# A change to a kernel

A Trainium2 kernel in raw Bass. Each change is traced through the code before it is run; then its result is given, and at the end why.

## The inputs

The reference program's inputs, by name, type and shape:

~~~text
x: float32 [2, 256, 512]
ctx_4096: float32 [2, 512, 512]
mask_BxSxS2_ff0: float32 [2, 256, 512]
g_xattn: float32 [4]
g_ffn: float32 [4]
L0_xattn_x1_scale: float32 [1]
L0_xattn_x1_zp: float32 [1]
L0_xattn_x2_scale: float32 [1]
L0_xattn_x2_zp: float32 [1]
L0_ffn_W_org: float32 [512, 512]
L0_ffn_lora_down: float32 [8, 512, 64]
L0_ffn_lora_up: float32 [8, 64, 512]
L0_ffn_lora_keys: float32 [8, 128]
L0_ffn_Wq: float32 [128, 512]
L1_xattn_Wq: float32 [512, 4096]
L1_xattn_Wk: float32 [512, 1024]
L1_xattn_Wv: float32 [512, 1024]
L1_xattn_Wo: float32 [4096, 512]
L1_xattn_q_norm_w: float32 [128]
L1_xattn_k_norm_w: float32 [128]
L1_ffn_c1_w: float32 [16, 512]
L1_ffn_c2_w: float32 [1792, 16]
L1_ffn_w1: float32 [1792, 512]
L1_ffn_w2t: float32 [1792, 512]
L2_xattn_wq: float32 [512, 4096]
L2_xattn_wk: float32 [512, 1024]
L2_xattn_wv: float32 [512, 1024]
L2_xattn_wo: float32 [4096, 512]
L2_ffn_W: float32 [512, 512]
L2_ffn_b: float32 [512]
L2_ffn_A: float32 [4, 8, 512]
L2_ffn_Bm: float32 [4, 512, 8]
L2_ffn_Wr: float32 [4, 512]
L3_xattn_Wq: float32 [1536, 512]
L3_xattn_Wk: float32 [384, 512]
L3_xattn_Wv: float32 [384, 512]
L3_xattn_Wo: float32 [512, 1536]
L3_ffn_gate_w: float32 [513, 3]
L3_ffn_gate_b: float32 [3]
L3_ffn_w1: float32 [3, 512, 512]
L3_ffn_b1: float32 [3, 512]
L3_ffn_w2: float32 [3, 512, 512]
L3_ffn_b2: float32 [3, 512]
~~~

## The kernel

This version passes the check below. Parts that the changes do not touch are left out, as marked.

~~~python
from contextlib import ExitStack
import numpy as np
import concourse.bass as bass
from concourse import mybir
F32 = mybir.dt.float32
BF16 = mybir.dt.bfloat16
ALU = mybir.AluOpType
ACT = mybir.ActivationFunctionType
AX = mybir.AxisListType
P = 128
D = 512
DC = D // P
# ... lines 13 to 25 left out
class Chain:
    def __init__(self, eng, sem):
        self.eng, self.sem, self.n = eng, sem, 0
    def __call__(self, ins):
        self.n += 1
        ins.then_inc(self.sem, 1)
        self.eng.wait_ge(self.sem, self.n)
# ... lines 33 to 40 left out
        self.xT = [self.sb(f"x_normed_T_{part}", [P, DC, TOK], BF16) for part in ("hi", "lo")]
        self.ctxT = [self.sb(f"context_T_{part}", [P, DC, NB * SC], BF16) for part in ("hi", "lo")]
        self.qkv_raw = self.sb("round_weights", [P, DC * (2 + GROUP) * P])
        self.qkv = [self.sb(f"round_weights_{part}", [P, DC * (2 + GROUP) * P], BF16) for part in ("hi", "lo")]
# ... lines 45 to 60 left out
class LayerNorm:
    def __init__(self, core, turn=True):
        self.c, self.n, self.turns = core, core.norms, core.turns
        core.norms, core.turns = core.norms + 1, core.turns + turn
        if self.n == 0:
            core.ln_sems = [core.sem(f"ln_{s}") for s in (
                "stats_done", "rstd_done", "normed", "turned", "hi_done", "lo_done")]
        self.stats_done, self.rstd_done, self.normed, self.turned, self.hi_done, self.lo_done = core.ln_sems
    def wait_stats(self, eng, k):
        eng.wait_ge(self.stats_done, 2 * NT * self.n + k)
    def wait_rstd(self, eng, k):
        eng.wait_ge(self.rstd_done, 2 * self.n + k)
    def wait_normed(self, eng, k):
        eng.wait_ge(self.normed, NT * self.n + k)
    def wait_turned(self, eng, k):
        eng.wait_ge(self.turned, DC * self.turns + k)
    def wait_hi(self, eng, k):
        eng.wait_ge(self.hi_done, DC * self.turns + k)
    def wait_lo(self, eng, k):
        eng.wait_ge(self.lo_done, DC * self.turns + k)
    def vector_norm(self, dve):
# ... lines 82 to 89 left out
        for t in range(NT):
            dve.tensor_scalar(c.xn[:, t, :], c.x[:, t, :], c.meanvar[:, t, 0:1], c.rstd[:, t:t + 1],
                              ALU.subtract, ALU.mult).then_inc(self.normed, 1)
# ... lines 93 to 98 left out
    def tensor_turn(self, pe):
        c = self.c
        for d in range(DC):
            for t in range(NT):
                if d == 0:
                    self.wait_normed(pe, t + 1)
                last = pe.transpose(c.bank(d, P, at=t * P), c.xn[:, t, d * P:(d + 1) * P], c.ident[:])
            last.then_inc(self.turned, 1)
    def scalar_hi(self, act):
        c = self.c
        for d in range(DC):
            self.wait_turned(act, d + 1)
            act.activation(c.xT[0][:, d, :], c.bank(d), ACT.Copy).then_inc(self.hi_done, 1)
    def vector_lo(self, dve):
        c = self.c
        for d in range(DC):
            self.wait_hi(dve, d + 1)
            dve.tensor_tensor(c.xT[1][:, d, :], c.bank(d), c.xT[0][:, d, :], ALU.subtract)\
               .then_inc(self.lo_done, 1)
    def wait_parts(self, eng):
        self.wait_hi(eng, DC)
        self.wait_lo(eng, DC)
def setup_and_quant_product(nc, core, a):
    c = core
    KT = SC // P
    ln = LayerNorm(c, turn=False)
# ... lines 125 to 132 left out
    with ExitStack() as st:
# ... lines 134 to 150 left out
        with nc.Block() as block:
# ... lines 152 to 159 left out
            def _(pool):
# ... lines 161 to 169 left out
                ln.gpsimd(pool)
                for d in range(DC):
                    pool.wait_ge(ctxT_hi, d + 1)
                    pool.tensor_tensor(c.ctxT[1][:, d, :], ctxT_raw[:, d, :], c.ctxT[0][:, d, :],
                                       ALU.subtract).then_inc(ctxT_lo, 1)
# ... lines 175 to 186 left out
            def _(dve):
                link = Chain(dve, q_chain)
                dve.wait_ge(loaded_x, 16)
                ln.vector_norm(dve)
# ... lines 191 to 196 left out
                for t in range(NT):
                    ln.wait_normed(dve, t + 1)
# ... lines 199 to 245 left out
class Attention:
# ... lines 247 to 251 left out
    def __init__(self, core, tag, gate, heads, hd, latents, w_qkv, norm=False, rope=False, mask=False):
# ... lines 253 to 261 left out
        if norm:
            self.jobs = [("Q0", 0, 0), ("Q1", 1, 0), ("K0", 2, 0), ("K1", 3, 0), ("N", 4, 1), ("R0", 6, 0),
                         ("R1", 6, 1), ("V0", 7, 0), ("V1", 7, 1)]
        elif rope:
            self.jobs = [("K0", 0, 0), ("Q0", 2, 0), ("Q1", 4, 0), ("V0", 6, 0)]
        else:
            self.jobs = [("K0", 0, 0), ("Q0", 1, 0), ("K1", 2, 0), ("Q1", 3, 0), ("V0", 6, 0), ("V1", 7, 0)]
        names = self.names = [j[0] for j in self.jobs]
        self.order = "QKV" if norm else "KQV"
        self.by = {"raw": [n[0] == "V" or (n[0] in "KQ" and not rope) for n in names], "act": [n != "N" for n in names],
# ... lines 272 to 277 left out
        signals = {
            "qkv_loaded": 16 * G, "wo_loaded": 16 * G, "extra_loaded": 16 * (2 * norm + 4 * rope + mask),
            "qkv_hi": 3 * G, "qkv_lo": 3 * G, "wo_hi": 4 * G, "wo_lo": 4 * G,
            "job_made": 2 * G * J, "job_raw": 2 * G * self.total["raw"], "job_act": 2 * G * self.total["act"], "job_dve": 2 * G * self.total["dve"],
# ... lines 282 to 286 left out
        self.before, found = {}, []
# ... lines 288 to 296 left out
    def need(self, eng, sem, g, per, more):
        if isinstance(g, int):
            if per * g + more > 0:
                eng.wait_ge(sem, self.before[sem.name] + per * g + more)
        else:
            assert per + more > 0
            eng.wait_ge(sem, g * per + (more + self.before[sem.name]))
# ... lines 304 to 319 left out
    def raw(self, ahead, j):
        return self.job_sb[(ahead * self.total["raw"] + self.count("raw", j)) % 2]
# ... lines 322 to 328 left out
    def job_cols(self, name):
        return {"K0": (0, SC), "K1": (SC, self.NK), "Q0": (0, 2), "Q1": (2, 4), "R0": (0, SC),
# ... lines 331 to 353 left out
    def wait_bank7(self, pe, g, last):
# ... lines 355 to 361 left out
        if not self.by["raw"][j]:
            self.need(pe, self.job_dve, g, *self.through("dve", ahead, j))
        else:
            self.need(pe, self.job_raw, g, *self.through("raw", ahead, j))
    def pe_job(self, pe, g, ahead, j, name, last7):
        c, b = self.c, ahead % 2
        HD = self.HD
# ... lines 369 to 378 left out
        if name[0] == "K":
            lo, hi = self.job_cols(name)
            src = c.ctxT if name == "K0" else c.xT
            base = b * SC if name == "K0" else b * SQ
# ... lines 383 to 424 left out
    def pe_slot(self, pe, g, s, live):
        c, U = self.c, self.UNITS
        HD = self.HD
# ... lines 428 to 481 left out
    def piece_cols(self, part):
        HD = self.HD
# ... lines 484 to 497 left out
    def act_raw(self, act, g, ahead, j, name):
        if not self.by["raw"][j]:
# ... lines 500 to 505 left out
        lo, hi = self.job_cols(name)
        n, parts = {"K": (hi - lo, self.HD), "Q": (BANK, self.HD), "V": ((hi - lo) * self.HD, P)}[name[0]]
        act.activation(self.raw(ahead, j)[0:parts, 0:n], self.c.bank(self.job_bank(j), n, parts), ACT.Copy).then_inc(self.job_raw, 1)
    def act_job(self, act, g, ahead, j, name):
# ... lines 510 to 522 left out
        else:
            raw = self.raw(ahead, j)
            self.need(act, self.job_raw, g, *self.through("raw", ahead, j))
            if name[0] == "K":
                lo, hi = self.job_cols(name)
                if self.norm:
                    act.activation(self.k_sq[0][:, lo:hi], raw[:, 0:hi - lo], ACT.Square)
                    last = act.activation(self.k_sq[1][:, lo:hi], raw[:, 0:hi - lo], ACT.Square)
                else:
                    last = act.activation(self.kT[b][0][0:HD, lo:hi], raw[0:HD, 0:hi - lo], ACT.Copy)
            elif name[0] == "Q":
                if self.norm:
                    lo, hi = self.job_cols(name)
                    act.activation(self.target(name, b, 0), raw[:], ACT.Copy, scale=self.qw[:, 0:1])
                    act.activation(self.q_sq[0][:, lo * SQ:hi * SQ], raw[:], ACT.Square)
                    last = act.activation(self.q_sq[1][:, lo * SQ:hi * SQ], raw[:], ACT.Square)
                else:
                    last = act.activation(self.target(name, b, 0), raw[0:HD, :], ACT.Copy)
            else:
                lo, hi = self.job_cols(name)
                last = act.activation(self.target(name, b, 0), raw[:, 0:(hi - lo) * HD], ACT.Copy)
        last.then_inc(self.job_act, 1)
    def target(self, name, b, part):
        lo, hi = self.job_cols(name)
# ... lines 547 to 562 left out
    def act_slot(self, act, g, s, live):
        c, U, HD = self.c, self.UNITS, self.HD
        if live:
# ... lines 566 to 568 left out
            E = self.E[s % 4]
# ... lines 570 to 605 left out
    def dve_job(self, dve, g, ahead, j, name, part=None):
# ... lines 607 to 611 left out
        if name == "N":
# ... lines 613 to 622 left out
            last = dve.tensor_tensor(self.r_parts[1][:], self.r[:, 0:self.KB], self.r_parts[0][:], ALU.subtract)
# ... lines 624 to 637 left out
        elif name[0] == "K":
            lo, hi = self.job_cols(name)
            self.need(dve, self.job_raw, g, *self.through("raw", ahead, j))
            self.need(dve, self.job_pool, g, *self.through("pool", ahead - 1, self.names.index("R1")))
            last = dve.tensor_scalar(self.k_raw[:, lo:hi], self.raw(ahead, j)[:, 0:hi - lo], self.kw[:, 0:1], None,
                                     ALU.mult)
        else:
            self.need(dve, self.job_act, g, *act_counts)
            last = dve.scalar_tensor_tensor(self.target(name, b, 1), self.raw(ahead, j)[:], self.qw[:, 0:1],
                                            self.target(name, b, 0), ALU.mult, ALU.subtract)
        last.then_inc(self.job_dve, 1)
    def dve_turned(self, dve, g, s, i):
        U, u = self.UNITS, s - self.LAG
        if self.has(g, U, u):
# ... lines 652 to 655 left out
            dve.tensor_tensor(self.pT[q % 2][1][:, blocks, h * P:(h + 1) * P],
                              self.c.bank(4 + m % 2, self.PER * P).rearrange("p (k q) -> p k q", q=P),
                              self.pT[q % 2][0][:, blocks, h * P:(h + 1) * P],
                              ALU.subtract).then_inc(self.pT_lo, 1)
    def dve_slot(self, dve, g, s, live):
# ... lines 661 to 695 left out
        if (s - self.WO + 1) % 4 == 0 and self.has(g, 4, q):
            self.need(dve, self.o_hi, g, 4, q + 1)
            dve.tensor_tensor(self.oT[q % 2][1][0:HD, :], c.bank(6, BANK, HD), self.oT[q % 2][0][0:HD, :],
                              ALU.subtract).then_inc(self.o_lo, 1)
# ... lines 700 to 713 left out
    def pool_split_qkv(self, pool, g, more, part):
        cols = self.piece_cols(part)
        self.need(pool, self.qkv_hi, g, 3, 3 * more + part + 1)
        pool.tensor_tensor(self.qkv[1][:, :, cols], self.qkv_raw[:, :, cols], self.qkv[0][:, :, cols],
                           ALU.subtract).then_inc(self.qkv_lo, 1)
    def pool_job(self, pool, g, ahead, j, name):
# ... lines 720 to 738 left out
        else:
            lo, hi = self.job_cols(name)
            n, parts = {"K": (hi - lo, HD), "Q": (BANK, HD), "V": ((hi - lo) * HD, P)}[name[0]]
            src = self.raw(ahead, j)[0:parts, 0:n]
        self.need(pool, self.job_act, g, *self.through("act", ahead, j))
        low, high = dst or (self.target(name, b, 1), self.target(name, b, 0))
        pool.tensor_tensor(low, src, high, ALU.subtract).then_inc(self.job_pool, 1)
    def pool_slot(self, pool, g, s, live):
        for j, name, ahead in self.slot_jobs(g, s, 0):
            self.pool_job(pool, g, ahead, j, name)
        if live and 7 <= s < 7 + GROUP:
            h = s - 7
            self.need(pool, self.wo_hi, g, 4, h + 1)
            pool.tensor_tensor(self.wo[1][0:self.HD, h, :], self.wo_raw[0:self.HD, h, :],
                               self.wo[0][0:self.HD, h, :], ALU.subtract).then_inc(self.wo_lo, 1)
# ... lines 754 to 757 left out
    def rounds(self, eng, slot):
        for s in range(self.UNITS):
            slot(eng, 0, s, True)
        with eng.Fori(1, self.G - 1) as g:
            for s in range(self.UNITS):
                slot(eng, g, s, True)
        for s in range(self.UNITS):
            slot(eng, self.G - 1, s, True)
        for s in range(self.LAST):
            slot(eng, self.G, s, False)
# ... lines 768 to 773 left out
            self.act_split_qkv(act, 0, 0, part)
    def first_lo(self, pool):
        for part in range(3):
            self.pool_split_qkv(pool, 0, 0, part)
    def run(self, w_o, extra):
        c, HD, ln = self.c, self.HD, LayerNorm(self.c)
        with ExitStack() as st:
            sb = lambda name, shape, dt=F32: c.sb(f"{self.tag}_{name}", shape, dt, st)
            pair = lambda name, shape: [sb(f"{name}_{p}", shape, BF16) for p in ("hi", "lo")]
            self.wo_raw, self.wo = sb("wo_raw", [P, GROUP, D]), pair("wo", [P, GROUP, D])
            self.kT = [pair(f"kT{b}", [P, self.NK]) for b in range(NB)]
            self.qT = [pair(f"qT{b}", [P, GROUP, SQ]) for b in range(NB)]
            self.v = [pair(f"v{b}", [P, self.KB, HD]) for b in range(NB)]
            self.job_sb = [sb(f"job{i}", [P, BANK]) for i in range(2)]
            self.E = [sb(f"probs{i}", [P, self.NK]) for i in range(4)]
            self.pT = [pair(f"pT{i}", [P, self.KB, GROUP * P]) for i in range(2)]
            self.oT = [pair(f"oT{i}", [P, GROUP * P]) for i in range(2)]
            self.top, self.bias, self.sums, self.recip = (
                sb(n, [P, self.UNITS]) for n in ("score_max", "exp_bias", "exp_sums", "exp_recip"))
            loads = []
            if self.norm:
                self.k_sq, self.q_sq = ([sb(n, [P, w])] + pair(n, [P, w]) for n, w in (
                    ("k_sq", self.NK), ("q_sq", GROUP * SQ)))
                self.k_raw, self.r_parts = sb("k_raw", [P, self.NK]), pair("inv_rms", [P, self.KB])
                self.ms, self.r = sb("mean_sq", [P, self.KB + 8]), sb("inv_rms", [P, self.KB + 8])
                self.q_scale = [sb(f"q_scale{b}", [P, 8]) for b in range(NB)]
                self.q_scale_neg = [sb(f"q_scale_neg{b}", [P, 8]) for b in range(NB)]
                self.qw, self.kw = sb("q_norm_w", [P, 1]), sb("k_norm_w", [P, 1])
                loads = [(self.qw, "qw"), (self.kw, "kw")]
            if self.rope:
                self.rot, self.rot2 = ([sb(f"{n}{i}", [P, BANK]) for i in range(2)] for n in ("rot", "rot_swap"))
                self.k_cos, self.k_sin, self.q_cos, self.q_sin = (
                    sb(n, [P, BANK]) for n in ("k_cos", "k_sin", "q_cos", "q_sin"))
                loads = [(self.k_cos, "k_cos"), (self.k_sin, "k_sin"), (self.q_cos, "q_cos"), (self.q_sin, "q_sin")]
            if self.mask:
                self.mask_sb = sb("mask", [P, NT, self.NK])
                loads.append((self.mask_sb, "mask"))
            WQKV, WO = DC * self.W, GROUP * D
            with c.nc.Block() as block:
                @block.sync
                def _(sp):
                    def load_wo(at):
                        sp.dma_start(self.wo_raw[0:HD].rearrange("p h n -> p (h n)"), w_o[:, at])\
                          .then_inc(self.wo_loaded, 16)
                    for dst, name in loads:
                        sp.dma_start(dst[:], extra[name]).then_inc(self.extra_loaded, 16)
                    self.load_qkv(sp, slice(WQKV, 2 * WQKV))
                    load_wo(slice(0, WO))
                    with sp.Fori(1, self.G - 1) as g:
                        self.need(sp, self.qkv_lo, g, 3, 3)
                        self.load_qkv(sp, bass.ds(g * WQKV + WQKV, WQKV))
                        self.need(sp, self.wo_lo, g, 4, 0)
                        load_wo(bass.ds(g * WO, WO))
                    self.need(sp, self.wo_lo, self.G - 1, 4, 0)
                    load_wo(slice((self.G - 1) * WO, self.G * WO))
                @block.gpsimd
                def _(pool):
                    ln.gpsimd(pool)
                    for j, (name, *_) in enumerate(self.jobs):
                        self.pool_job(pool, 0, 0, j, name)
                    self.rounds(pool, self.pool_slot)
                @block.scalar
                def _(act):
                    ln.scalar_hi(act)
                    if loads:
                        self.need(act, self.extra_loaded, 0, 0, 16 * len(loads))
                    for j, (name, *_) in enumerate(self.jobs):
                        self.act_raw(act, 0, 0, j, name)
                        self.act_job(act, 0, 0, j, name)
                    self.rounds(act, self.act_slot)
                @block.vector
                def _(dve):
                    ln.vector_norm(dve)
                    ln.vector_lo(dve)
                    if loads:
                        self.need(dve, self.extra_loaded, 0, 0, 16 * len(loads))
                    for j, (name, *_) in enumerate(self.jobs):
                        self.dve_job(dve, 0, 0, j, name, 0)
                        if name == "N":
                            self.dve_job(dve, 0, 0, j, name, 1)
# ... lines 854 to 864 stand in the diff
        self.c, self.tag, self.st, self.items = core, tag, st, []
        self.hi_done, self.lo_done = core.sem(f"{tag}_w_hi"), core.sem(f"{tag}_w_lo")
    def add(self, name, shape, raw=None):
        if raw is None:
            raw = self.c.sb(f"{self.tag}_{name}_raw", shape, F32, self.st)
        hi, lo = (self.c.sb(f"{self.tag}_{name}_{p}", shape, BF16, self.st) for p in ("hi", "lo"))
        self.items.append((raw, hi, lo, self.c.sem(f"{self.tag}_{name}_loaded")))
        return raw, [hi, lo]
    def load(self, sp, i, src):
        sp.dma_start(self.items[i][0][:], src).then_inc(self.items[i][3], 16)
    def scalar_hi(self, act, i):
        raw, hi, _, loaded = self.items[i]
        act.wait_ge(loaded, 16)
        act.activation(hi[:], raw[:], ACT.Copy).then_inc(self.hi_done, 1)
    def low(self, eng, i):
        raw, hi, lo, _ = self.items[i]
        eng.wait_ge(self.hi_done, i + 1)
        eng.tensor_tensor(lo[:], raw[:], hi[:], ALU.subtract).then_inc(self.lo_done, 1)
    def wait(self, pe, i):
        pe.wait_ge(self.hi_done, i + 1)
        pe.wait_ge(self.lo_done, i + 1)
def lora_experts(nc, core, a, after):
    c, E, R, K = core, 8, 64, 128
    ln = LayerNorm(c)
    S = lambda n: c.sem(f"l0f_{n}")
    small, mean_done, chain_sem, q_done, q_rep, score_done, bias_done, exp_done, coef_done = (S(n) for n in (
        "small_loaded", "mean_done", "chain", "q_done", "q_repeated", "scores_done", "bias_done", "exp_done",
        "coef_done"))
    h_done, h_scaled, h_hi, h_lo, out_done, x_done = (S(n) for n in (
        "h_done", "h_scaled", "h_hi", "h_lo", "out_done", "x_done"))
    with ExitStack() as st:
        w = Pieces(c, "l0f", st)
        _, down = w.add("down", [P, DC, E * R])
        _, worg = w.add("worg", [P, DC, D])
        _, up = w.add("up", [P, E * R // P, D])
        sb = lambda name, shape, dt=F32: c.sb(f"l0f_{name}", shape, dt, st)
        wq, keys = sb("wq", [P, DC, K]), sb("keys", [K, E])
        xm, q_all, coef = sb("x_mean", [P, DC, NB]), sb("q_all", [K, NB, P]), sb("coef", [P, NB, E])
        top, bias, sums, rec = (sb(n, [P, NB]) for n in ("top", "bias", "sums", "recip"))
        rowc = sb("row_coef", [P, NB, E * R // P])
        hf = sb("h_float", [P, E * R // P, TOK])
        hT = [sb(f"h_{p}", [P, E * R // P, TOK], BF16) for p in ("hi", "lo")]
        M = E * R // P
        with nc.Block() as block:
            @block.sync
            def _(sp):
                w.load(sp, 0, a["l0_down"])
                sp.dma_start(wq[:], a["l0_wq"]).then_inc(small, 16)
                sp.dma_start(keys[:], a["l0_keys"]).then_inc(small, 16)
                w.load(sp, 1, a["l0_worg"])
                w.load(sp, 2, a["l0_up"])
                after.first_load(sp)
            @block.gpsimd
            def _(pool):
                ln.gpsimd(pool)
                for i in range(3):
                    w.low(pool, i)
                for m in range(M):
                    pool.wait_ge(h_hi, m + 1)
                    pool.tensor_tensor(hT[1][:, m, :], hf[:, m, :], hT[0][:, m, :], ALU.subtract).then_inc(h_lo, 1)
                after.first_lo(pool)
            @block.scalar
            def _(act):
                w.scalar_hi(act, 0)
                ln.scalar_hi(act)
                for i in (1, 2):
                    w.scalar_hi(act, i)
                for b in range(NB):
                    act.wait_ge(bias_done, 1)
                    act.activation(coef[:, b, :], c.bank(5, E, at=b * E), ACT.Exp, bias=bias[:, b:b + 1],
                                   scale=float(K) ** -0.5, accum_out=sums[:, b:b + 1]).then_inc(exp_done, 1)
                for m in range(M):
                    act.wait_ge(h_scaled, m + 1)
                    act.activation(hT[0][:, m, :], hf[:, m, :], ACT.Copy).then_inc(h_hi, 1)
                after.first_hi(act)
            @block.vector
            def _(dve):
                link = Chain(dve, chain_sem)
                ln.vector_norm(dve)
                ln.vector_lo(dve)
                for d in range(DC):
                    dve.reduce_sum(xm[:, d, :], c.bank(d).rearrange("p (b s) -> p b s", b=NB), AX.X)\
                       .then_inc(mean_done, 1)
                dve.wait_ge(q_done, 1)
                for b in range(NB):
                    dve.tensor_scalar(q_all[:, b, :], c.bank(4, 1, at=b).to_broadcast([K, P]), 1.0 / SQ, None,
                                      ALU.mult).then_inc(q_rep, 1)
                dve.wait_ge(score_done, 1)
                link(dve.reduce_max(top[:], c.bank(5, NB * E).rearrange("p (b e) -> p b e", b=NB), AX.X))
                dve.tensor_scalar(bias[:], top[:], -float(K) ** -0.5, None, ALU.mult).then_inc(bias_done, 1)
                dve.wait_ge(exp_done, NB)
                link(dve.reciprocal(rec[:], sums[:]))
                link(dve.tensor_tensor(coef[:], coef[:], rec[:].unsqueeze(2).to_broadcast([P, NB, E]), ALU.mult))
                dve.tensor_copy(rowc[0:R], coef[0:R, :, 0:E:2]).then_inc(coef_done, 1)
                dve.tensor_copy(rowc[R:P], coef[R:P, :, 1:E:2]).then_inc(coef_done, 1)
                dve.wait_ge(coef_done, 2)
                for m in range(M):
                    dve.wait_ge(h_done, m + 1)
                    for b in range(NB):
                        last = dve.tensor_scalar(hf[:, m, b * SQ:(b + 1) * SQ], c.bank(m, SQ, at=b * SQ),
                                                 rowc[:, b, m:m + 1], None, ALU.mult)
                    last.then_inc(h_scaled, 1)
                for t in range(NT):
                    dve.wait_ge(out_done, t + 1)
                    dve.scalar_tensor_tensor(c.x[:, t, :], c.bank(4 + t), c.gates[:, 1:2], c.x[:, t, :],
                                             ALU.mult, ALU.add).then_inc(x_done, 1)
            @block.tensor
            def _(pe):
                ln.tensor_turn(pe)
                ln.wait_parts(pe)
                pe.wait_ge(mean_done, DC)
                pe.wait_ge(small, 32)
                for d in range(DC):
                    last = pe.matmul(c.bank(4, NB), wq[:, d, :], xm[:, d, :], start=d == 0, stop=d == DC - 1)
                last.then_inc(q_done, 1)
                w.wait(pe, 0)
                for m in range(M):
                    for d in range(DC):
                        last = three(pe, c.bank(m), [v[:, d, m * P:(m + 1) * P] for v in down],
                                     [v[:, d, :] for v in c.xT], d == 0, d == DC - 1)
                    last.then_inc(h_done, 1)
                    if m == 0:
                        pe.wait_ge(q_rep, NB)
                        for b in range(NB):
                            last = pe.matmul(c.bank(5, E, at=b * E), q_all[:, b, :], keys[:], start=True, stop=True)
                        last.then_inc(score_done, 1)
                pe.wait_ge(coef_done, 2)
                w.wait(pe, 1)
                for t in range(NT):
                    for d in range(DC):
                        three(pe, c.bank(4 + t), [v[:, d, t * P:(t + 1) * P] for v in c.xT],
                              [v[:, d, :] for v in worg], d == 0, False)
                w.wait(pe, 2)
                pe.wait_ge(h_lo, M)
                for t in range(NT):
                    for m in range(M):
                        last = three(pe, c.bank(4 + t), [v[:, m, t * P:(t + 1) * P] for v in hT],
                                     [v[:, m, :] for v in up], False, m == M - 1)
                    last.then_inc(out_done, 1)
def sparse_rows(nc, core, a, after):
    c, F, SP_, RANK = core, 1792, 32, 16
    BL, M = F // SP_, F // P
    ln = LayerNorm(c)
    S = lambda n: c.sem(f"l1f_{n}")
    small, zeroed, xf_done, u_done, u_saved, inter_done, chain_sem, eq_done, key_done, mask_done = (S(n) for n in (
        "small_loaded", "zeroed", "x_float_done", "u_done", "u_saved", "inter_done", "chain", "eq_done",
        "key_done", "mask_done"))
    mT_done, h_done, h_saved, h_masked, h_hi, h_lo, out_used, out_done, x_done = (S(n) for n in (
        "mask_turned", "h_done", "h_saved", "h_masked", "h_hi", "h_lo", "out_used", "out_done", "x_done"))
    with ExitStack() as st:
        w = Pieces(c, "l1f", st)
        sb = lambda name, shape, dt=F32: c.sb(f"l1f_{name}", shape, dt, st)
        w1_raw = sb("w1_raw", [P, DC * F])
        w1 = [w.add(f"w1_{d}", [P, F], w1_raw[:, d * F:(d + 1) * F])[1] for d in range(DC)]
        h_all = w1_raw[:].rearrange("p (m t) -> p m t", t=TOK)
        w2_raw = sb("w2_raw", [P, M // 2, D])
        w2 = [w.add(f"w2_{i}", [P, M // 2, D], w2_raw)[1] for i in range(2)]
        c1, c2 = sb("c1", [P, DC, P]), sb("c2", [P, F])
        u = sb("u", [P, TOK])
        mx, eq, key = sb("block_max", [P, BL]), sb("at_max", [P, BL, SP_], BF16), sb("key", [P, BL, SP_], BF16)
        key_max, rev = sb("key_max", [P, BL], BF16), sb("place_value", [P, SP_])
        mask = sb("chosen", [P, NT, F], BF16)
        hf = [sb(f"h_float{i}", [P, TOK]) for i in range(2)]
        hT = [[sb(f"h{i}_{p}", [P, TOK], BF16) for p in ("hi", "lo")] for i in range(2)]
        inter = c.ps[:, 0:F].rearrange("p (n s) -> p n s", s=SP_)
        with nc.Block() as block:
            @block.sync
            def _(sp):
                sp.wait_ge(zeroed, 2)
                sp.dma_start(c1[:, :, 0:RANK], a["l1_c1"]).then_inc(small, 16)
                sp.dma_start(c2[0:RANK, :], a["l1_c2"]).then_inc(small, 16)
# ... lines 1036 to 1046 stand in the diff
                pool.memset(c2[:], 0.0).then_inc(zeroed, 1)
                ln.gpsimd(pool)
                for i in (0, 2, DC, DC + 1):
                    w.low(pool, i)
                after.first_lo(pool)
                for m in range(M):
                    pool.wait_ge(h_hi, m + 1)
                    pool.tensor_tensor(hT[m % 2][1][:], hf[m % 2][:], hT[m % 2][0][:], ALU.subtract).then_inc(h_lo, 1)
            @block.scalar
            def _(act):
                ln.scalar_hi(act)
                for d in range(DC):
                    ln.wait_lo(act, d + 1)
                    act.activation(c.xn[:, d, :], c.bank(d), ACT.Copy).then_inc(xf_done, 1)
# ... lines 1061 to 1074 stand in the diff
                    if m >= 2:
                        act.wait_ge(out_used, m - 1)
                    act.activation(hT[m % 2][0][:], hf[m % 2][:], ACT.Copy).then_inc(h_hi, 1)
            @block.vector
            def _(dve):
                link = Chain(dve, chain_sem)
                ln.vector_norm(dve)
                ln.vector_lo(dve)
                for i in (1, 3):
                    w.low(dve, i)
                dve.wait_ge(small, 48)
                for t in range(NT):
                    dve.wait_ge(inter_done, t + 1)
                    link(dve.reduce_max(mx[:], inter, AX.X))
                    dve.tensor_tensor(eq[:], inter, mx[:].unsqueeze(2).to_broadcast([P, BL, SP_]),
                                      ALU.is_equal).then_inc(eq_done, 1)
                    dve.wait_ge(eq_done, t + 1)
                    link(dve.tensor_tensor(key[:], eq[:], rev[:].unsqueeze(1).to_broadcast([P, BL, SP_]), ALU.mult))
                    link(dve.reduce_max(key_max[:], key[:], AX.X))
                    dve.tensor_tensor(mask[:, t, :].rearrange("p (n s) -> p n s", s=SP_), key[:],
                                      key_max[:].unsqueeze(2).to_broadcast([P, BL, SP_]), ALU.is_equal)\
                       .then_inc(mask_done, 1)
                for m in range(M):
                    dve.wait_ge(h_saved, m + 1)
                    dve.wait_ge(mT_done, m + 1)
                    if m >= 2:
                        dve.wait_ge(h_lo, m - 1)
                    dve.tensor_tensor(hf[m % 2][:], h_all[:, m, :], c.bank(m % 2), ALU.mult).then_inc(h_masked, 1)
                for t in range(NT):
                    dve.wait_ge(out_done, t + 1)
                    dve.scalar_tensor_tensor(c.x[:, t, :], c.bank(4 + t), c.gates[:, 3:4], c.x[:, t, :],
                                             ALU.mult, ALU.add).then_inc(x_done, 1)
            @block.tensor
            def _(pe):
                ln.tensor_turn(pe)
                pe.wait_ge(small, 48)
                for d in range(DC):
                    pe.wait_ge(xf_done, d + 1)
                    last = pe.matmul(c.bank(4), c1[:, d, :], c.xn[:, d, :], start=d == 0, stop=d == DC - 1)
                last.then_inc(u_done, 1)
                pe.wait_ge(u_saved, 1)
                for t in range(NT):
                    if t:
                        pe.wait_ge(eq_done, t)
                    for n in range(0, F, BANK):
                        last = pe.matmul(c.ps[:, n:min(n + BANK, F)], u[:, t * P:(t + 1) * P],
                                         c2[:, n:min(n + BANK, F)], start=True, stop=True)
                    last.then_inc(inter_done, 1)
                    w.wait(pe, DC - 1)
                    for m in range(max(4 * t - 2, 0), 4 * t + 2):
                        if m >= 2:
                            pe.wait_ge(h_saved, m - 1)
                        for d in range(DC):
                            last = three(pe, c.bank(6 + m % 2), [v[:, m * P:(m + 1) * P] for v in w1[d]],
                                         [v[:, d, :] for v in c.xT], d == 0, d == DC - 1)
                        last.then_inc(h_done, 1)
                def turn_choices(m):
                    if m >= 2:
                        pe.wait_ge(h_masked, m - 1)
                    for t in range(NT):
                        if m == 0:
                            pe.wait_ge(mask_done, t + 1)
                        last = pe.matmul(c.bank(m % 2, P, at=t * P), mask[:, t, m * P:(m + 1) * P], c.ident16[:],
                                         start=True, stop=True)
                    last.then_inc(mT_done, 1)
                pe.wait_ge(eq_done, NT)
                turn_choices(0)
                turn_choices(1)
                pe.wait_ge(h_saved, M)
                w.wait(pe, DC + 1)
                for m in range(M):
                    if m + 2 < M:
                        turn_choices(m + 2)
                    pe.wait_ge(h_lo, m + 1)
                    for t in range(NT):
                        last = three(pe, c.bank(4 + t), [v[:, t * P:(t + 1) * P] for v in hT[m % 2]],
                                     [v[:, m % (M // 2), :] for v in w2[m // (M // 2)]], m == 0, m == M - 1)
                        if m == M - 1:
                            last.then_inc(out_done, 1)
                    if m < M - 1:
                        last.then_inc(out_used, 1)
def gated_lora(nc, core, a, after):
    c, E, R = core, 4, 8
    G = E * R + E
    ln = LayerNorm(c)
    S = lambda n: c.sem(f"l2f_{n}")
    small, zeroed, ga_done, chain_sem, sub_done, exp_done, gp_done, gp_turned, gp_hi, gp_lo, out_done, x_done = (
        S(n) for n in ("small_loaded", "zeroed", "proj_done", "chain", "sub_done", "exp_done", "mix_done",
                       "mix_turned", "mix_hi", "mix_lo", "out_done", "x_done"))
    with ExitStack() as st:
        w = Pieces(c, "l2f", st)
        _, ar = w.add("a_wr", [P, DC, G])
        _, wt = w.add("w", [P, DC, D])
        bm_raw, bm = w.add("bm", [P, D])
        sb = lambda name, shape, dt=F32: c.sb(f"l2f_{name}", shape, dt, st)
        bias = sb("bias", [P, D])
        top, sums = sb("top", [P, NT]), sb("sums", [P, NT])
        e = sb("gate", [P, NT, E])
        gp = sb("mix", [P, NT, P])
        gpT = [sb(f"mix_T_{p}", [P, TOK], BF16) for p in ("hi", "lo")]
        tmp = sb("out", [P, NT, D])
        ga = c.bank(4, NT * G).rearrange("p (t g) -> p t g", t=NT)
        with nc.Block() as block:
            @block.sync
            def _(sp):
                w.load(sp, 0, a["l2_awr"])
                w.load(sp, 1, a["l2_w"])
                sp.wait_ge(zeroed, 2)
                sp.dma_start(bm_raw[0:E * R, :], a["l2_bm"]).then_inc(w.items[2][3], 16)
                sp.dma_start(bias[:], a["l2_b"]).then_inc(small, 16)
                after.first_load(sp)
            @block.gpsimd
            def _(pool):
                pool.memset(gp[:], 0.0).then_inc(zeroed, 1)
                pool.memset(bm_raw[:], 0.0).then_inc(zeroed, 1)
                ln.gpsimd(pool)
                for i in range(3):
                    w.low(pool, i)
                after.first_lo(pool)
            @block.scalar
            def _(act):
                w.scalar_hi(act, 0)
                ln.scalar_hi(act)
                for i in (1, 2):
                    w.scalar_hi(act, i)
                act.wait_ge(sub_done, 1)
                act.activation(e[:], e[:], ACT.Exp).then_inc(exp_done, 1)
                act.wait_ge(gp_turned, 1)
                act.activation(gpT[0][:], c.bank(5), ACT.Copy).then_inc(gp_hi, 1)
                after.first_hi(act)
            @block.vector
            def _(dve):
                link = Chain(dve, chain_sem)
                each = lambda v, n: v[:].unsqueeze(2).to_broadcast([P, NT, n])
                ln.vector_norm(dve)
                ln.vector_lo(dve)
                dve.wait_ge(ga_done, 1)
                link(dve.reduce_max(top[:], ga[:, :, E * R:], AX.X))
                dve.tensor_tensor(e[:], ga[:, :, E * R:], each(top, E), ALU.subtract).then_inc(sub_done, 1)
                dve.wait_ge(exp_done, 1)
                link(dve.reduce_sum(sums[:], e[:], AX.X))
                link(dve.reciprocal(sums[:], sums[:]))
                link(dve.tensor_scalar(sums[:], sums[:], 2.0, None, ALU.mult))
                link(dve.tensor_tensor(e[:], e[:], each(sums, E), ALU.mult))
                dve.wait_ge(zeroed, 1)
                for t in range(NT):
                    dve.tensor_tensor(gp[:, t, 0:E * R].rearrange("p (e r) -> p e r", e=E),
                                      ga[:, t, 0:E * R].rearrange("p (e r) -> p e r", e=E),
                                      e[:, t, :].unsqueeze(2).to_broadcast([P, E, R]), ALU.mult).then_inc(gp_done, 1)
                dve.wait_ge(gp_hi, 1)
                dve.tensor_tensor(gpT[1][:], c.bank(5), gpT[0][:], ALU.subtract).then_inc(gp_lo, 1)
                dve.wait_ge(small, 16)
                for t in range(NT):
                    dve.wait_ge(out_done, t + 1)
                    link(dve.tensor_tensor(tmp[:, t, :], c.bank(t), bias[:], ALU.add))
                    dve.scalar_tensor_tensor(c.x[:, t, :], tmp[:, t, :], c.gates[:, 5:6], c.x[:, t, :],
                                             ALU.mult, ALU.add).then_inc(x_done, 1)
            @block.tensor
            def _(pe):
                ln.tensor_turn(pe)
                ln.wait_parts(pe)
                w.wait(pe, 0)
# ... lines 1237 to 1241 left out
                w.wait(pe, 1)
# ... lines 1243 to 1250 left out
                w.wait(pe, 2)
# ... lines 1252 to 1256 left out
def routed_experts(nc, core, a):
    c, E, M = core, 3, D // P
    VIS = int(SQ * 0.3)
    ln = LayerNorm(c)
    S = lambda n: c.sem(f"l3f_{n}")
    small, sel_done, abs_done, tot_done, gate_made, chain_sem, sub_done, exp_done, pick_done, pick_rep, coef_done = (
        S(n) for n in ("small_loaded", "row0_done", "abs_done", "totals_done", "gate_made", "chain", "sub_done",
                       "exp_done", "picks_done", "picks_repeated", "coef_done"))
    pre_done, act_done, a_hi, a_lo, out_done, x_done = (
        S(n) for n in ("pre_done", "act_done", "act_hi", "act_lo", "out_done", "x_done"))
    with ExitStack() as st:
        w = Pieces(c, "l3f", st)
        w1, w2 = [], []
        for e in range(E):
            w1.append(w.add(f"w1_{e}", [P, DC, D])[1])
            w2.append(w.add(f"w2_{e}", [P, M, D])[1])
# ... lines 1273 to 1275 left out
        b1, b2 = sb("b1", [P, E, M]), sb("b2", [P, E, D])
# ... lines 1277 to 1286 left out
        aT = [[sb(f"act{i}_{p}", [P, M, TOK], BF16) for p in ("hi", "lo")] for i in range(2)]
        tmp = [sb(f"out{i}", [P, D]) for i in range(2)]
        with nc.Block() as block:
            @block.sync
            def _(sp):
                w.load(sp, 6, a["l3_gate_w"])
# ... lines 1293 to 1295 left out
                for i in order:
                    w.load(sp, i, a["l3_w1" if i % 2 == 0 else "l3_w2"][:, i // 2])
            @block.gpsimd
            def _(pool):
# ... lines 1300 to 1302 left out
                ln.gpsimd(pool)
                for n, i in enumerate([6] + order):
                    raw, hi, lo, _ = w.items[i]
                    pool.wait_ge(w.hi_done, n + 1)
                    pool.tensor_tensor(lo[:], raw[:], hi[:], ALU.subtract).then_inc(w.lo_done, 1)
                for n in range(E * M):
                    e, m = n // M, n % M
                    pool.wait_ge(a_hi, n + 1)
                    pool.tensor_tensor(aT[e % 2][1][:, m, :], af[n % 2][:], aT[e % 2][0][:, m, :], ALU.subtract)\
                        .then_inc(a_lo, 1)
            @block.scalar
            def _(act):
                w.scalar_hi(act, 6)
                ln.scalar_hi(act)
                for d in range(DC):
                    ln.wait_lo(act, d + 1)
# ... lines 1319 to 1331 left out
                for n in range(E * M):
                    e, m = n // M, n % M
# ... lines 1334 to 1343 left out
            def _(dve):
# ... lines 1345 to 1353 left out
                ln.vector_norm(dve)
                ln.vector_lo(dve)
# ... lines 1356 to 1371 left out
                dve.tensor_tensor(s[:], s[:], each(t4), ALU.subtract).then_inc(sub_done, 1)
# ... lines 1373 to 1403 left out
            def _(pe):
                def ready(n):
                    pe.wait_ge(w.hi_done, n)
                    pe.wait_ge(w.lo_done, n)
                def up(e):
                    ready(2 + order.index(2 * e))
                    for m in range(M):
                        n = e * M + m
                        if n >= M:
                            pe.wait_ge(act_done, n - M + 1)
# ... lines 1414 to 1417 left out
                def down(e):
                    ready(2 + order.index(2 * e + 1))
                    pe.wait_ge(a_lo, (e + 1) * M)
                    for t in range(NT):
                        if e:
                            pe.wait_ge(x_done, (e - 1) * NT + t + 1)
                        for m in range(M):
                            last = three(pe, c.bank(4 + t), [v[:, m, t * P:(t + 1) * P] for v in aT[e % 2]],
                                         [v[:, m, :] for v in w2[e]], m == 0, m == M - 1)
                        last.then_inc(out_done, 1)
                ln.tensor_turn(pe)
                ln.wait_parts(pe)
# ... lines 1430 to 1488 left out
def lay_out(v):
# ... lines 1490 to 1512 left out
    d["l1_w1"], d["l1_w2"] = columns(v["L1_ffn_w1"].T), columns(v["L1_ffn_w2t"])
# ... lines 1514 to 1536 left out
~~~

## The check

Each version is built for the chip and then run in the instruction-level simulator with its race detector on. The run must end, and the outputs must be finite and agree with the reference within bounds. A version can fail by a data race, a semaphore race, a deadlock, NaN or inf, wrong values, a read of memory that it has not written, or a refusal by the build. The simulator fills memory that was never written with NaN and refuses most reads of bytes that still belong to an earlier tile.

## Change 1, to the kernel above

~~~diff
--- before.py
+++ after.py
@@ -854,11 +854,15 @@
                     self.rounds(dve, self.dve_slot)
                 @block.tensor
                 def _(pe):
-                    ln.tensor_turn(pe)
-                    ln.wait_parts(pe)
+                    if self.names[0] != "K0":
+                        ln.tensor_turn(pe)
+                        ln.wait_parts(pe)
                     for j, (name, *_) in enumerate(self.jobs):
                         before = [i for i in range(j) if self.job_bank(i) == self.job_bank(j)]
                         self.pe_job(pe, 0, 0, j, name, ("job", before[-1], 0) if before else None)
+                        if name == self.names[0] == "K0":
+                            ln.tensor_turn(pe)
+                            ln.wait_parts(pe)
                     self.rounds(pe, self.pe_slot)
 class Pieces:
     def __init__(self, core, tag, st):
@@ -1036,11 +1040,10 @@
                 sp.dma_start(rev[:], a["place_value"]).then_inc(small, 16)
                 for d in range(DC):
                     w.load(sp, d, a["l1_w1"][:, d, :])
+                w.load(sp, DC, a["l1_w2"][:, 0:M // 2, :])
                 after.first_load(sp)
-                for i in range(2):
-                    if i:
-                        sp.wait_ge(w.lo_done, DC + 1)
-                    w.load(sp, DC + i, a["l1_w2"][:, i * M // 2:(i + 1) * M // 2, :])
+                sp.wait_ge(w.lo_done, DC + 1)
+                w.load(sp, DC + 1, a["l1_w2"][:, M // 2:M, :])
             @block.gpsimd
             def _(pool):
                 pool.memset(c1[:], 0.0).then_inc(zeroed, 1)
@@ -1061,14 +1064,14 @@
                 w.scalar_hi(act, 0)
                 act.wait_ge(u_done, 1)
                 act.activation(u[:], c.bank(4), ACT.Copy).then_inc(u_saved, 1)
-                for i in range(1, DC):
+                for i in range(1, DC + 1):
                     w.scalar_hi(act, i)
                 for m in range(M):
                     act.wait_ge(h_done, m + 1)
                     act.activation(h_all[:, m, :], c.bank(6 + m % 2), ACT.Relu).then_inc(h_saved, 1)
-                    if m in (2, 4):
-                        w.scalar_hi(act, DC + m // 2 - 1)
-                    if m == 6:
+                    if m == 7:
+                        w.scalar_hi(act, DC + 1)
+                    if m == 9:
                         after.first_hi(act)
                 for m in range(M):
                     act.wait_ge(h_masked, m + 1)
~~~

### Trace

1. The diff, hunk by hunk.
 - Hunk 1, tensor queue of `Attention.run`: for lists whose first job is "K0" (the `rope` list and the plain one), `ln.tensor_turn(pe)` and `ln.wait_parts(pe)` move behind `pe_job` for K0. Touched: `turned`, banks 0 to 3, the bank of job 0, `ctxT`, `xT`.
 - Hunk 2, sync queue of `sparse_rows`: the load of item DC (`w2_raw`, first half) moves ahead of `after.first_load(sp)`. The wait `lo_done >= DC + 1` and the load of item DC+1 stay behind it.
 - Hunk 3, scalar queue of `sparse_rows`: `for i in range(1, DC + 1)` now converts item DC ahead of the `m` loop. Item DC+1 moves from `m == 4` to `m == 7`, and `after.first_hi` from `m == 6` to `m == 9`. Touched: `hi_done`, and through it `lo_done`.

2. Hunk 1, operands. K0 has `src = c.ctxT if name == "K0" else c.xT`, so it reads no `xT`, and skipping `wait_parts` removes no ordering for its moving data. `ctxT` is written in `setup_and_quant_product`, an earlier block. The weights come from `qkv` parts, made by the preceding `first_hi`/`first_lo`; K0's own waits stand in left-out lines and are not changed. Q0 and the later jobs that read `xT` still follow `wait_parts`, because that call stands inside the loop right after K0.

3. Hunk 1, bank. Could the turn overwrite K0's product before it is copied out? `tensor_turn` writes `c.bank(d, P, at=t * P)` for d = 0..3, and the scalar queue runs `ln.scalar_hi(act)` before `act_raw` reads `c.bank(self.job_bank(j), ...)`. If K0's bank were 0 to 3, the product would be lost. `job_bank` is left out. The second field of the job tuples serves two jobs at a time (6, 6 and 7, 7 in the norm list), which reads like a slot number rather than a bank, and `pe_job` takes an argument named `last7` beside `wait_bank7`. The printed lines do not show a bank among 0 to 3, so no failure follows from them.

4. Hunk 1, cycles. The scalar queue waits for `turned`, which PE posts after K0. K0 needs nothing the scalar queue makes later in this block on the printed lines, since the first round's weights are split in the preceding block. No printed cycle results.

5. Hunk 2, the shared buffer. `w2_raw` is the raw of items DC = 4 and DC+1 = 5. The load of item 5 waits for `lo_done >= 5`. Item 5's own low part needs `hi_done >= 6`, which needs that load, so the only five increments available are items 0, 1, 2, 3 and 4. Item 4's low part in turn waits for its high part. Both readers of the first half are therefore finished before the overwrite. The early load writes a buffer that has no earlier user in this block.

6. Hunk 3, progress. At m = 7 the scalar queue waits for the load of item 5, which needs `lo_done >= 5`. The pool reaches item 4 with only `hi_done >= 5` to wait for, and DVE runs items 1 and 3 before its `inter_done` waits. At m = 9 `first_hi` uses weights whose load was issued before that wait. PE's product m = 7 needs `h_saved` and `eq_done`, none of which needs item 5. No hang appears.

7. Hunk 3, `lo_done` counts. Two queues increment it. Pool: `for i in (0, 2, DC, DC + 1): w.low(pool, i)`. DVE: `for i in (1, 3): w.low(dve, i)`. Each `low` waits only for `hi_done >= i + 1`. PE waits with `w.wait(pe, DC - 1)`, that is `hi_done >= 4` and `lo_done >= 4`, and then reads both parts of `w1[0..3]`.
 In the old order `hi_done` reached 5 only at `m == 2`, after `h_done >= 3`. PE posts that after passing this wait. So the four increments had to be items 0, 1, 2, 3.

8. Same wait after the change. The scalar queue converts items 1, 2, 3, 4 in a row after `u_saved`, so `hi_done` goes 2, 3, 4, 5 without waiting for PE products. Can item 4's low part come before item 3's? Pool does items 0, 2, then 4 once `hi_done` is 5. DVE does item 1, then item 3 once `hi_done` is 4. Nothing makes pool wait for DVE: `low` has no wait on `lo_done`, and the scalar queue has none on it either in these lines. With DVE behind, the increments 0, 2, 4 from pool and 1 from DVE give `lo_done` = 4 while item 3 is still unwritten.

9. Does another PE wait close it? At t = 0 PE runs the `inter` matmuls, with `u_saved` before them, and then `w.wait(pe, DC - 1)`. The wait on `eq_done` stands under `if t:`, so it is absent on the first trip. `xf_done` follows `vector_lo`, which precedes DVE's items 1 and 3. `small` is set by DMA. For t = 0, m runs over `range(0, 2)`, and d = 3 reads `w1[3]` low. Nothing orders this read behind DVE's item 3 except the count. For t = 1 the wait `eq_done >= 1` does follow DVE's item 3, so only m = 0 and m = 1 are exposed.
 The Trainium skill describes the engines as parallel instruction streams that synchronize only through semaphores, so the usual speed of DVE against pool orders nothing.

10. Other counts. `w.wait(pe, DC + 1)` needs 6 of 6 and is exact. The stores `h_all[:, m, :]` overwrite `w1_raw`: 14 × TOK fills DC × F = 7168 when TOK = 512, so item 3's raw lies at m >= 10, long after `eq_done`. The first stores overlie item 0, whose low part is the pool's first and must be among any four increments. m = 0 and 1 thus add no second fault.

11. Weighing. Hunk 2 closes, and hunk 1 rests on an unseen bank number without showing a fault. Hunk 3 lets `lo_done >= 4` be met by two different sets of increments, {0,1,2,3} or {0,1,2,4}. In simulator time DVE probably finishes item 3 first, so values would likely come out right, but the detector judges ordering. The expected report is a semaphore race on the `lo_done` wait, with the dependent read of `w1[3]` low as the data-race face of the same fault.

Verdict before the run: it fails with a semaphore race (chance of passing: 12 in 100).

### Result

The version failed with a semaphore race.

~~~text
SemaphoreRace: Pool (I-5596) increments semaphore 193:l1f_w_lo from 4 to 5 and is not ordered after PE (I-5910)'s wait for it >= 4, which can be met by DVE (I-5766) (incremented it to 2), DVE (I-5768) (incremented it to 4) and also by DVE (I-5766) (incremented it to 2) and this update: on hardware the wait may pass after either.
~~~

## Trying a fix

Step 8 found it: Pool I-5596, raising semaphore 193 from 4 to 5, is item 4's low part; DVE I-5766 and I-5768 are items 1 and 3; PE I-5910 waits for 4. Pool must wait for all four first, which spares PE a dependence on item 4.

~~~diff
--- before.py
+++ after.py
@@ -1051,4 +1051,6 @@
                 ln.gpsimd(pool)
                 for i in (0, 2, DC, DC + 1):
+                    if i == DC:
+                        pool.wait_ge(w.lo_done, DC)
                     w.low(pool, i)
                 after.first_lo(pool)
~~~

Before item 4 only items 0 to 3 can raise `lo_done`, so Pool's new wait for 4 is exact, and the increment to 5 follows every increment that PE counts. DVE's items 1 and 3 need only `hi_done`, after `vector_lo`, so no cycle arises. The sync queue's wait for 5 stays exact. The chief risk is a fault of hunk 1 hidden so far, since `job_bank` is left out. Chance of passing: 86 in 100.

The patched version passed the check.

The pass confirms that Pool's `wait_ge(w.lo_done, DC)` cures the race, with hunks 2 and 3 in place; no run tested hunk 1 alone, and the patched version was not run on a chip. It gives up the overlap of Pool's item 4 with DVE's items 1 and 3. "Pool must wait" is too strong: `w.wait(pe, DC)` would make PE's count exact too.

## Why change 1 failed

The deciding rule, from the message and the code, is that a wait on a count fed by two queues needs one possible set of increments, or the uncounted increment ordered after the wait or after those it counts. Before the change, `h_done >= 3` held item 4's conversion behind PE's wait. A chip could be harmed too (not run): the Trainium skill's architecture page says that engines run in parallel and synchronize only through semaphores.

The trace in hindsight. The forecast before the first run was right. Steps 7 to 9 decided it and hold, with the alternative set {0,1,2,4} that the message confirms. Step 11's guess that DVE finishes item 3 first is borne out by the order of the counts in the message. Step 3 rested on the left-out `job_bank`, and steps 2 and 4 partly on left-out waits of K0; the patched version keeps hunk 1, so its pass settles those doubts for the check. The same holds for the early load in step 5 and for `m == 7` and `m == 9` in step 6. The data race foreseen as another face of the fault was not reported.

To carry over. When work is moved earlier and two engines increment the same counting semaphore, list every set of increments that can reach each waited value, and check that something still holds the later item's increment behind the wait, or behind the increments that the wait counts.
